# A change to a kernel

A Trainium2 kernel in raw Bass. Each change is traced through the code before it is run; then its result is given, and at the end why.

## The inputs

From the reference program:

~~~python
kernel_name = 'mk_hybrid_d2_jaxref_r8_af8f7c'
~~~

The reference program's inputs, by name, type and shape:

~~~text
L0_attn_a_x: float32 [4, 1024, 128]
L0_attn_a_W_in: float32 [512, 128]
L0_attn_a_conv_w: float32 [256, 4]
L0_attn_a_conv_b: float32 [256]
L0_attn_a_W_xproj: float32 [33, 256]
L0_attn_a_A_log: float32 [16]
L0_attn_a_D_param: float32 [256]
L0_attn_a_W_out: float32 [128, 256]
L0_attn_b_qkv_weight: float32 [384, 128]
L0_attn_b_proj_weight: float32 [128, 128]
L0_attn_b_proj_bias: float32 [128]
L0_ffn_router_W: float32 [128, 15]
L0_ffn_router_b: float32 [15]
L0_ffn_sW1: float32 [128, 128]
L0_ffn_sb1: float32 [128]
L0_ffn_sW2: float32 [128, 128]
L0_ffn_sb2: float32 [128]
L0_ffn_eW1: float32 [15, 128, 128]
L0_ffn_eb1: float32 [15, 128]
L0_ffn_eW2: float32 [15, 128, 128]
L0_ffn_eb2: float32 [15, 128]
L1_attn_a_Wq: float32 [128, 128]
L1_attn_a_Wk: float32 [128, 128]
L1_attn_a_Wv: float32 [128, 128]
L1_attn_a_Wbeta: float32 [64, 128]
L1_attn_a_bbeta: float32 [64]
L1_attn_a_Wmix: float32 [64, 128]
L1_attn_a_bmix: float32 [64]
L1_attn_a_Wout: float32 [128, 128]
L1_attn_a_bout: float32 [128]
L1_attn_a_ln_g: float32 [128]
L1_attn_a_ln_b: float32 [128]
L1_attn_b_W_qkv: float32 [384, 128]
L1_attn_b_b_qkv: float32 [384]
L1_attn_b_W_o: float32 [128, 128]
L1_attn_b_b_o: float32 [128]
L1_ffn_router_W: float32 [128, 15]
L1_ffn_router_b: float32 [15]
L1_ffn_sW1: float32 [128, 128]
L1_ffn_sb1: float32 [128]
L1_ffn_sW2: float32 [128, 128]
L1_ffn_sb2: float32 [128]
L1_ffn_eW1: float32 [15, 128, 128]
L1_ffn_eb1: float32 [15, 128]
L1_ffn_eW2: float32 [15, 128, 128]
L1_ffn_eb2: float32 [15, 128]
~~~

## The kernel

This version passes the check below. Parts that the changes do not touch are left out, as marked.

~~~python
from contextlib import ExitStack
import numpy as np
import concourse.bass as bass
from concourse import mybir
P = 128
BATCH, SEQ = 4, 1024
TILES = BATCH * SEQ // P
TPB = SEQ // P
GT = 4
BLK = GT * P
BLOCKS = TILES // GT
LN_EPS = 1e-5
# ... lines 13 to 19 left out
class Chain:
    def __init__(self, eng, sem, base=0):
        self.eng, self.sem, self.base, self.n = eng, sem, base, 0
    def link(self, ins):
        self.n += 1
        ins.then_inc(self.sem, 1)
        self.eng.wait_ge(self.sem, self.base + self.n)
class Banks:
    def __init__(self, psum):
        self.psum, self.taken = psum, 0
    def take(self, *dims):
        n = int(np.prod(dims)) // BLK
        banks = self.psum[:, self.taken:self.taken + n, :].rearrange("p n k -> p (n k)")
        self.taken += n
        letters = " ".join("abcd"[:len(dims)])
        return banks.rearrange(f"p ({letters}) -> p {letters}", **dict(zip("abcd", dims)))
def wide(col, n):
    return col.unsqueeze(len(col.shape)).to_broadcast(list(col.shape) + [n])
def shape_constants():
    ident = np.eye(P, dtype=np.float32)
# ... lines 40 to 50 left out
    return {
# ... lines 52 to 57 left out
        "mamba": {
            "sum_mid": to_target - before_mid,
            "sum_rest": (same & (t[:, None] > t[None, :])).astype(np.float32),
            "sum_sel": np.concatenate([totals, totals * (t <= middle).astype(np.float32)[:, None]], axis=1),
            "chunk_mask": totals,
            "chunk_causal": to_target,
            "ones_col": np.ones((P, 1), np.float32),
        },
# ... lines 66 to 71 stand in the diff
        "soft": {
            "sel": select_parts(),
            "shift_rows": np.stack([np.zeros(P), t % 32 < 2], axis=1).astype(np.float32),
            "head_rows": (t[:, None] // 32 == np.arange(4)[None, :]).astype(np.float32),
            "causal": later * minus,
        },
    }
def select_parts():
    sel = np.zeros((P, 2, 2, P), np.float32)
# ... lines 81 to 86 left out
class Prenorm:
    def __init__(self, nc, ctx, const, x, name, xt_ps, parities=2):
        self.nc, self.const, self.x = nc, const, x
        def sb(n, shape):
            return ctx.enter_context(nc.sbuf_tensor(f"{name}_{n}", shape, F32))
        def sem(n):
            return nc.alloc_semaphore(f"{name}_{n}")
        self.stats = sb("stats", [P, GT, 6])
        self.mv = sb("mv", [P, GT, 2])
        self.rstd = sb("rstd", [P, GT])
        self.pause = sb("pause", [1, 4])
        self.xn = sb("xn", [P, GT, P])
        self.xt = sb("xt", [P, parities, BLK])
        self.xt_ps = xt_ps
        self.stat_link, self.stats_ready = sem("stat_link"), sem("stats_ready")
        self.rstd_ready, self.xn_ready = sem("rstd_ready"), sem("xn_ready")
        self.xt_ps_ready, self.xt_ready = sem("xt_ps_ready"), sem("xt_ready")
    def statistics(self, dve, q, tile=None):
        self.moments(dve, q, tile)
        self.aggregate(dve, q)
    def moments(self, dve, q, tile=None):
        tile = tile or (lambda j: q * GT + j)
        dve.wait_ge(self.xn_ready, q)
# ... lines 110 to 122 stand in the diff
        self.nc.gpsimd.tensor_tensor(self.rstd[:, :], self.mv[:, :, 1], self.const["minus_half"][:, 0:GT],
                                     ALU.pow).then_inc(self.rstd_ready, 1)
    def scale(self, dve, q, tile=None, xn_used=None, xn_free=None):
        tile = tile or (lambda j: q * GT + j)
        dve.wait_ge(self.rstd_ready, q + 1)
        dve.wait_ge(xn_free if xn_free is not None else self.xt_ps_ready, q)
        if xn_used is not None:
            dve.wait_ge(xn_used, q)
# ... lines 131 to 133 left out
        ins.then_inc(self.xn_ready, 1)
    def transpose(self, pe, q):
        pe.wait_ge(self.xn_ready, q + 1)
        pe.wait_ge(self.xt_ready, q)
        for j in range(GT):
            ins = pe.transpose(self.xt_ps[:, j, :], self.xn[:, j, :], self.const["ident"][:, :])
        ins.then_inc(self.xt_ps_ready, 1)
    def copy(self, act, q, p, xt_used=None):
        act.wait_ge(self.xt_ps_ready, q + 1)
        if xt_used is not None:
            act.wait_ge(*xt_used)
        self.nc.scalar.copy(self.xt[:, p, :], self.xt_ps[:, :, :]).then_inc(self.xt_ready, 1)
NS = 16
SW = 32
DI = 2 * P
HALVES = 2
CONV = 4
CHUNK = 32
CHUNKS = P // CHUNK
# ... lines 153 to 157 left out
STEP_ROWS = 16
def mamba_stage(nc, x, const, w, loaded, name):
    with ExitStack() as ctx:
        def sb(n, shape, dt=F32):
            return ctx.enter_context(nc.sbuf_tensor(f"{name}_{n}", shape, dt))
        def sem(n):
            return nc.alloc_semaphore(f"{name}_{n}")
# ... lines 165 to 172 left out
def mamba_scan(nc, x, const, w, loaded, name, y, gate, xc, flag, coef_dram):
    with ExitStack() as ctx:
        def sb(n, shape, dt=F32):
            return ctx.enter_context(nc.sbuf_tensor(f"{name}_{n}", shape, dt))
        def sem(n):
            return nc.alloc_semaphore(f"{name}_{n}")
        banks = Banks(const["psum"])
        tr_ps = banks.take(GT, P)
        ring_ps = banks.take(2, BATCH, P)
        small_ps = banks.take(BLK)
        g_ps = tr_ps
        y_ps = banks.take(HALVES, BATCH, P)
        u_ps = banks.take(CHUNKS, DI)
        DBL, CUM, REST, SEL = 0, 160, 288, 416
        norm = Prenorm(nc, ctx, const, x, name + "_n", parities=1, xt_ps=tr_ps)
# ... lines 188 to 218 left out
        ring_ready, ring_used = sem("ring_ready"), sem("ring_used")
# ... lines 220 to 225 left out
        hm_ready, y_ready, y_copied = sem("hm_ready"), sem("y_ready"), sem("y_copied")
        link_sem, coef_stored, verdict_ready, sum_ready, flag_ready = (
            sem("link"), sem("coef_stored"), sem("verdict_ready"), sem("sum_ready"), sem("flag_ready"))
        out_coef_ready, conv_link, prep_link = sem("out_coef_ready"), sem("conv_link"), sem("prep_link")
        block = ctx.enter_context(nc.Block())
        RING = 6
        def tiles(eng, scan):
# ... lines 233 to 260 left out
        def _(pe):
            pe.wait_ge(*loaded)
            pe.wait_ge(init_done, 1)
            def project(a, tr_free):
# ... lines 265 to 338 left out
            def project(a):
                norm.copy(act, a, 0)
                for i in range(HALVES):
                    act.wait_ge(ring_ready, RING * a + i + 1)
                    act.wait_ge(halo_done, a)
                    nc.scalar.copy(xp[:, i, :, CONV - 1:], ring_ps[:, i, :, :]).then_inc(ring_used, 1)
                for i in range(HALVES):
                    act.wait_ge(ring_ready, RING * a + 2 + i + 1)
                    nc.scalar.activation(tz[:, i, :, :], ring_ps[:, i, :, :], ACT.Tanh, scale=0.5).then_inc(tz_done, 1)
# ... lines 348 to 354 left out
            def decays(a):
                act.wait_ge(hm_ready, a)
                act.wait_ge(sums_ready, a + 1)
                nc.scalar.activation(e_pos[:, :], small_ps[:, CUM:CUM + P], ACT.Exp)
                nc.scalar.activation(e_neg[:, :], small_ps[:, CUM:CUM + P], ACT.Exp, scale=-1.0)
                nc.scalar.activation(e_rest[:, :], small_ps[:, REST:REST + P], ACT.Exp)
                nc.scalar.activation(coef[:, 2, :], la[:, :, :], ACT.Exp)
                nc.scalar.activation(sel[:, :], small_ps[:, SEL:SEL + 2 * CHUNKS], ACT.Exp).then_inc(exps_done, 1)
# ... lines 363 to 385 left out
        def _(dve):
            dve.wait_ge(*loaded)
            dve.wait_ge(init_done, 1)
            STEPS, PREP_STEPS, CONV_STEPS = 16, 16, HALVES * (CONV - 1)
# ... lines 390 to 533 left out
def mamba_steps(nc, name, y, xc, flag, coef_dram):
    with ExitStack() as ctx:
# ... lines 536 to 540 left out
        step_link = nc.alloc_semaphore(f"{name}_step_link")
# ... lines 542 to 625 left out
def ffn_stage(nc, x, const, w, loaded, name, out=None, fetch=None):
    with ExitStack() as ctx:
        def sb(n, shape, dt=F32):
            return ctx.enter_context(nc.sbuf_tensor(f"{name}_{n}", shape, dt))
        def sem(n):
            return nc.alloc_semaphore(f"{name}_{n}")
        banks = Banks(const["psum"])
        h_ps = banks.take(2, BLK)
        y_ps = banks.take(Y_BANKS, GT, P)
        norm = Prenorm(nc, ctx, const, x, name + "_n", xt_ps=banks.take(GT, P))
# ... lines 636 to 650 left out
        h_ready, relu_done, y_ready, acc_done = sem("h_ready"), sem("relu_done"), sem("y_ready"), sem("acc_done")
# ... lines 652 to 753 left out
            def copy_x(q, p):
                norm.copy(act, q, p)
                nc.scalar.copy(xt_parts[:, p, 0, :], norm.xt_ps[:, :, :]).then_inc(xt_high, 1)
# ... lines 757 to 782 left out
        def _(dve):
            STEPS = 1 + 3 + 3
# ... lines 785 to 858 left out
BPB = BLOCKS // BATCH
def linear_attention_stage(nc, x, const, w, loaded, name):
    with ExitStack() as ctx:
        def sb(n, shape, dt=F32):
            return ctx.enter_context(nc.sbuf_tensor(f"{name}_{n}", shape, dt))
        def sem(n):
            return nc.alloc_semaphore(f"{name}_{n}")
        banks = Banks(const["psum"])
        norm = Prenorm(nc, ctx, const, x, name + "_n", xt_ps=banks.take(GT, P))
# ... lines 868 to 871 left out
        y_ps = banks.take(GT, P)
        RD = P // 4
        qt = sb("qt", [P, BPB, BLK])
        kv = sb("kv", [P, GT, 2 * P + 1])
# ... lines 876 to 882 left out
        nd_ready, ratio_link, ratio_ready = sem("nd_ready"), sem("ratio_link"), sem("ratio_ready")
        rt_ps_ready, rt_ready = sem("rt_ps_ready"), sem("rt_ready")
        y_ready, x_done = sem("y_ready"), sem("x_done")
# ... lines 886 to 900 left out
        def _(pe):
# ... lines 902 to 912 left out
            def state(q):
# ... lines 914 to 967 left out
        def _(act):
            act.wait_ge(one_set, 1)
            def copy_x(q):
                norm.copy(act, q, q % BPB, (q_ready, q - 1) if q >= BPB else None)
            def features(q):
                act.wait_ge(kv_ps_ready, q + 1)
                act.wait_ge(vk_added, q)
                for half in range(2):
                    tiles = slice(half * GT // 2, (half + 1) * GT // 2)
# ... lines 977 to 1001 left out
        def _(dve):
# ... lines 1003 to 1006 left out
            def heads(b):
                dve.wait_ge(vk_added, BPB * (b + 1))
                if b:
                    dve.wait_ge(nd_ready, BPB * b)
# ... lines 1011 to 1013 left out
            def divide(q):
                dve.wait_ge(nd_ready, q + 1)
# ... lines 1016 to 1019 left out
                nc.vector.reciprocal(rden[:, :, :], rden[:, :, :]).then_inc(ratio_link, 1)
# ... lines 1021 to 1026 left out
            def add(q):
                dve.wait_ge(y_ready, q + 1)
                dve.wait_ge(bias_added, q + 1)
                xq = x[:, q * GT:(q + 1) * GT, :]
                nc.vector.tensor_tensor(xq, y_ps[:, :, :], xq, ALU.add).then_inc(x_done, 1)
# ... lines 1032 to 1035 left out
            for q in range(0, BLOCKS, BPB):
# ... lines 1037 to 1042 left out
                    normalise(q + 4)
                add(q)
                if more:
                    heads(q // BPB + 1)
                add(q + 1)
HD4 = 4
RH = P // HD4
DECAYS = 2
# ... lines 1051 to 1059 stand in the diff
            return ctx.enter_context(nc.sbuf_tensor(f"{name}_{n}", shape, dt))
        def sem(n):
# ... lines 1062 to 1121 stand in the diff
                for dst, src in fetch[0]:
                    sp.dma_start(dst, src).then_inc(fetch[1], 16)
# ... lines 1124 to 1370 stand in the diff
                ins.then_inc(z_link, 1)
                dve.wait_ge(z_link, 2 * q + 1)
                nc.vector.memset(norm.pause[:, 0:1], 0.0)
                for j in range(GT):
# ... lines 1375 to 1423 stand in the diff
PROBS = 4
VW = 32
KTS = ((0, 4), (1, 8))
E_STEPS = 2 * sum(n for _, n in KTS)
PV_STEPS = E_STEPS // 2
PV_LAG = 4
def exp_steps():
    return [(qb, kt, pair, kt == 0, kt == n - 1) for qb, n in KTS for kt in range(n) for pair in range(HT // 2)]
# ... lines 1432 to 1434 left out
        for half in range(1 + i // GT):
# ... lines 1436 to 1443 left out
def softmax_events():
    first, second = stack_events(0, 0), stack_events(0, 1)
# ... lines 1446 to 1487 left out
def softmax_stage(nc, x, const, w, loaded, name):
    with ExitStack() as ctx:
        def sb(n, shape, dt=F32):
            return ctx.enter_context(nc.sbuf_tensor(f"{name}_{n}", shape, dt))
        def sem(n):
            return nc.alloc_semaphore(f"{name}_{n}")
        banks = Banks(const["psum"])
# ... lines 1495 to 1498 left out
        norm = Prenorm(nc, ctx, const, x, name + "_n", parities=1, xt_ps=misc_ps)
        xt = norm.xt[:, 0, :]
        sel = sb("sel", [P, HT, 2, 2, P], F32R)
        ident = sb("ident", [P, P], F32R)
# ... lines 1503 to 1512 left out
        shift = sb("shift", [P, BLK])
# ... lines 1514 to 1525 left out
        ESTEPS, MJOBS = exp_steps(), max_jobs()
# ... lines 1527 to 1535 left out
        def own_rows(eng, u, p, done):
            now = slice(p * BLK, (p + 1) * BLK)
# ... lines 1538 to 1544 left out
        def run(event, step):
            for ev in START:
                event(*ev)
            for u in range(UNITS):
                for n in range(E_STEPS):
                    step(u, n)
                    for ev in UNIT_EVENTS[u][n]:
                        event(*ev)
        block = ctx.enter_context(nc.Block())
        @block.gpsimd
        def _(pool):
# ... lines 1556 to 1558 left out
            def event(kind, *at):
# ... lines 1560 to 1566 left out
                if kind == "stat":
# ... lines 1568 to 1570 left out
                    tiles = x[:, q * GT:(q + 1) * GT, :]
# ... lines 1572 to 1755 left out
        def _(dve):
# ... lines 1757 to 1759 left out
            def event(kind, *at):
# ... lines 1761 to 1783 left out
                if kind == "m":
                    u, j = at
                    i, half, width, heads = MJOBS[j]
# ... lines 1787 to 1815 left out
                if kind == "y":
# ... lines 1817 to 1820 left out
                    xq = x[:, q * GT:(q + 1) * GT, :]
# ... lines 1822 to 1827 left out
def hybrid_kernel(nc, arrays, out):
    with ExitStack() as ctx:
# ... lines 1830 to 1849 left out
        const, const_copies = resident("const_")
        const["psum"] = ctx.enter_context(nc.psum_tensor("psum", [P, 8, BLK], F32))
# ... lines 1852 to 1855 left out
        first = [(x[:, :, :], arrays["x"].rearrange("b (t p) c -> p (b t) c", p=P))] + const_copies + mamba_copies
# ... lines 1857 to 1886 left out
def host_layout(a):
    def t(m):
        return np.swapaxes(m, -1, -2)
# ... lines 1890 to 1911 left out
    lin = {"q": t(qkv[:P]), "kv": t(qkv[P:]), "proj": t(a[m + "proj_weight"]), "proj_row": a[m + "proj_bias"][None]}
    m = "L1_attn_a_"
    c = np.arange(P)
    head, swapped = c // HD4, c // HD4 * HD4 + (c + HD4 // 2) % HD4
    rows = [a[m + "Wq"], a[m + "Wq"][swapped], a[m + "Wk"], a[m + "Wk"][swapped]]
    rows += [a[m + "Wv"][head * HD4 + i] for i in range(HD4)]
    rows += [a[m + "Wbeta"][head * DECAYS + i] for i in range(DECAYS)]
    ret = {
# ... lines 1920 to 1926 stand in the diff
    m = "L1_attn_b_"
    qkv, b = a[m + "W_qkv"], a[m + "b_qkv"]
    soft = {
        "qk": np.stack([t(qkv[:P]), t(qkv[P:2 * P])], axis=1), "v": t(qkv[2 * P:]),
        "qk_b": t(b[:2 * P].reshape(2, P)), "v_row": b[None, 2 * P:],
        "o": t(a[m + "W_o"]), "o_row": a[m + "b_o"][None],
    }
# ... lines 1934 to 1940 left out
def kernel(**inputs):
# ... lines 1942 to 1945 left out
    arrays = {n: nc.dram_tensor("in_" + n, v.shape, mybir.dt.from_np(v.dtype), kind="ExternalInput").ap()
# ... lines 1947 to 1951 left out
~~~

## The check

Each version is built for the chip and then run in the instruction-level simulator with its race detector on. The run must end, and the outputs must be finite and agree with the reference within bounds. A version can fail by a data race, a semaphore race, a deadlock, NaN or inf, wrong values, a read of memory that it has not written, or a refusal by the build. The simulator fills memory that was never written with NaN and refuses most reads of bytes that still belong to an earlier tile.

## Change 1, to the kernel above

~~~diff
--- before.py
+++ after.py
@@ -66,6 +66,8 @@
         "ret": {
             "head_sel": np.kron(np.eye(P // 4, dtype=np.float32), np.ones((4, 1), np.float32)),
             "half": np.full((P, 1), 0.5, np.float32),
+            "spread": ((t[:, None, None] // 32 == np.arange(4)[None, :, None])
+                       & (t[:, None, None] % 32 == t[None, None, :] % 32)).astype(np.float32),
             "cos": np.cos(angle),
             "sin": np.sin(angle) * np.where(d < 2, -1, 1).astype(np.float32)[:, None],
         },
@@ -110,13 +112,15 @@
         for j in range(GT):
             ins = self.nc.vector.bn_stats(self.stats[:, j, :], self.x[:, tile(j), :])
         ins.then_inc(self.stat_link, 1)
-    def aggregate(self, dve, q):
+    def aggregate(self, dve, q, negate=False):
         dve.wait_ge(self.stat_link, 2 * q + 1)
         self.nc.vector.memset(self.pause[:, 0:1], 0.0)
         for j in range(GT):
             ins = self.nc.vector.bn_aggr(self.mv[:, j, :], self.stats[:, j, :])
         ins.then_inc(self.stat_link, 1)
         dve.wait_ge(self.stat_link, 2 * q + 2)
+        if negate:
+            self.nc.vector.tensor_scalar(self.mv[:, :, 0], self.mv[:, :, 0], -1.0, None, ALU.mult)
         self.nc.vector.tensor_scalar_add(self.mv[:, :, 1], self.mv[:, :, 1], LN_EPS).then_inc(self.stats_ready, 1)
     def invert(self, pool, q):
         pool.wait_ge(self.stats_ready, q + 1)
@@ -1051,9 +1055,15 @@
 BETA_MIN, BETA_MAX = 0.85, 0.9995
 DEN_EPS = 1e-6
 STATES = HD4 + 1
-POOL_STATES = ((1, 2), (1,))
 W_V, W_BETA = 4, 8
-RING = 8
+JOBS = (0, 1, 2, 3, W_BETA, W_BETA + 1, W_V, W_V + 1, W_V + 2, W_V + 3)
+RING_BANKS = 3
+KEPT = 4
+def read_by_tanh(n):
+    return JOBS[n % len(JOBS)] >= W_BETA
+def readers_up_to(n):
+    tanh = sum(read_by_tanh(k) for k in range(n + 1))
+    return tanh if read_by_tanh(n) else n + 1 - tanh
 def retention_stage(nc, x, const, w, loaded, name, fetch=None):
     with ExitStack() as ctx:
         def sb(n, shape, dt=F32):
@@ -1062,60 +1072,50 @@
             return nc.alloc_semaphore(f"{name}_{n}")
         banks = Banks(const["psum"])
         norm = Prenorm(nc, ctx, const, x, name + "_n", xt_ps=banks.take(GT, P))
-        ring_ps = banks.take(2, BLK)
-        beta_ps = banks.take(BLK)
-        num_ps = banks.take(DECAYS, GT, HD4, RH)
-        den_ps = banks.take(4, GT, RH)
+        ring_ps = banks.take(RING_BANKS, BLK)
+        num_ps = banks.take(DECAYS, BLK)
+        small_ps = banks.take(4, P)
         y_ps = banks.take(GT, P)
-        mix_ps = beta_ps[:, 0:GT * RH].rearrange("p (t h) -> p t h", t=GT)
+        den_ps, mix_ps = small_ps[:, 0:DECAYS, :], small_ps[:, DECAYS, :]
         mix_w = sb("mix_w", [P, RH])
-        mix_b = sb("mix_b", [1, RH])
+        half_mix_b = sb("half_mix_b", [P, 1])
         half_b = sb("half_b", [P, DECAYS])
+        eps = sb("eps", [P, 1])
+        shift = sb("shift", [P, GT])
         rope_a = sb("rope_a", [P, 2, BLK])
         rope_b = sb("rope_b", [P, 2, BLK])
         rot = sb("rot", [P, 2, BLK])
         ex = sb("ex", [P, 2, BLK])
         th = sb("th", [P, DECAYS, BLK])
-        mix_th = sb("mix_th", [P, GT, RH])
+        mix_th = sb("mix_th", [P, P])
         phi = sb("phi", [P, 2, 2, BLK])
         kv = sb("kv", [P, 2, HD4, BLK])
         beta = sb("beta", [P, 2, DECAYS, BLK])
-        mix = sb("mix", [P, 2, DECAYS, GT, RH])
+        mix = sb("mix", [P, 2, DECAYS, P])
         state = sb("state", [P, DECAYS, STATES, BLK])
-        carry = sb("carry", [P, DECAYS, STATES])
-        rd = sb("rd", [P, DECAYS, GT, RH])
-        ym = sb("ym", [P, DECAYS, GT, HD4, RH])
-        ytok = sb("ytok", [P, GT, P])
-        yt = sb("yt", [P, BLK])
-        res = sb("res", [P, TILES, P])
+        prod = sb("prod", [P, STATES, BLK])
+        num = sb("num", [P, DECAYS, BLK])
+        rd = sb("rd", [P, DECAYS, P])
+        ym = sb("ym", [P, DECAYS, BLK])
+        res = sb("res", [P, KEPT, GT, P])
         z = sb("z", [P, GT, P])
         zn = sb("zn", [P, GT, P])
         z_stats = sb("z_stats", [P, GT, 6])
         z_mv = sb("z_mv", [P, GT, 2])
         z_rstd = sb("z_rstd", [P, GT])
-        weights_ready, res_ready = sem("weights_ready"), sem("res_ready")
-        ring_ready, ring_used = sem("ring_ready"), sem("ring_used")
-        beta_ps_ready, tanh_done, beta_ready, clipped = sem("beta_ps_ready"), sem("tanh_done"), sem("beta_ready"), sem("clipped")
+        z_shift = sb("z_shift", [P, GT])
+        weights_ready, shift_ready, res_ready = sem("weights_ready"), sem("shift_ready"), sem("res_ready")
+        ring_ready, ring_used, tanh_done = sem("ring_ready"), sem("ring_used"), sem("tanh_done")
+        beta_ready, clipped = sem("beta_ready"), sem("clipped")
         mix_ps_ready, mix_tanh_done, mix_ready = sem("mix_ps_ready"), sem("mix_tanh_done"), sem("mix_ready")
         rot_ready, neg_done, exp_done, phi_ready = sem("rot_ready"), sem("neg_done"), sem("exp_done"), sem("phi_ready")
-        scanned, carried, prod_dve, prod_pool = sem("scanned"), sem("carried"), sem("prod_dve"), sem("prod_pool")
-        nd_ready, den_used, div_link = sem("nd_ready"), sem("den_used"), sem("div_link")
-        ytok_ready, yt_ps_ready, yt_ready, y_ready = sem("ytok_ready"), sem("yt_ps_ready"), sem("yt_ready"), sem("y_ready")
-        z_ready, z_link, z_stats_ready, z_rstd_ready = sem("z_ready"), sem("z_link"), sem("z_stats_ready"), sem("z_rstd_ready")
-        zn_link, setup_link, x_done = sem("zn_link"), sem("setup_link"), sem("x_done")
+        scanned, den_prod, num_prod = sem("scanned"), sem("den_prod"), sem("num_prod")
+        den_ready, num_ready, num_copied, den_copied = sem("den_ready"), sem("num_ready"), sem("num_copied"), sem("den_copied")
+        inverted, rd_ready, spread_ready, ym_ready = sem("inverted"), sem("rd_ready"), sem("spread_ready"), sem("ym_ready")
+        y_ready, z_ready, z_link, z_stats_ready = sem("y_ready"), sem("z_ready"), sem("z_link"), sem("z_stats_ready")
+        z_rstd_ready, z_shift_ready, zn_ready = sem("z_rstd_ready"), sem("z_shift_ready"), sem("zn_ready")
+        gained, x_done = sem("gained"), sem("x_done")
         block = ctx.enter_context(nc.Block())
-        def exists(q):
-            return not isinstance(q, int) or 0 <= q < BLOCKS
-        def run(eng, prologue, iteration, epilogue):
-            prologue()
-            iteration(0, 0)
-            iteration(1, 1)
-            with eng.Fori(1, BATCH - 1) as b:
-                iteration(BPB * b, 0)
-                iteration(BPB * b + 1, 1)
-            iteration(BLOCKS - 2, 0)
-            iteration(BLOCKS - 1, 1)
-            epilogue()
         if fetch is not None:
             @block.sync
             def _(sp):
@@ -1124,247 +1124,287 @@
         @block.gpsimd
         def _(pool):
             pool.wait_ge(*loaded)
+            def invert(q):
+                norm.invert(pool, q)
+                pool.wait_ge(norm.rstd_ready, q + 1)
+                nc.gpsimd.tensor_tensor(shift[:, :], norm.mv[:, :, 0], norm.rstd[:, :], ALU.mult).then_inc(shift_ready, 1)
             def rotate(a):
+                pool.wait_ge(phi_ready, a)
                 for i in range(2):
-                    pool.wait_ge(ring_used, RING * a + 2 * i + 2)
-                    pool.wait_ge(phi_ready, a)
+                    pool.wait_ge(ring_used, readers_up_to(len(JOBS) * a + 2 * i + 1))
                     nc.gpsimd.tensor_tensor(rot[:, i, :], rope_a[:, i, :], rope_b[:, i, :], ALU.add)\
                         .then_inc(rot_ready, 1)
-            def products(q, p, m):
-                pool.wait_ge(carried, DECAYS * q + m + 1)
-                for s in POOL_STATES[m]:
-                    st = state[:, m, s, :]
-                    ins = nc.gpsimd.tensor_tensor(st, st, phi[:, p, 0, :], ALU.mult)
-                ins.then_inc(prod_pool, 1)
+            def keep(a):
+                pool.wait_ge(norm.xn_ready, a + 1)
+                if a >= KEPT:
+                    pool.wait_ge(z_ready, a - KEPT + 1)
+                row = [P, GT, P]
+                tiles = slice(a * GT, (a + 1) * GT)
+                nc.gpsimd.tensor_tensor(res[:, a % KEPT, :, :], norm.xn[:, :, :],
+                                        w["out_bias"][:, :].unsqueeze(1).to_broadcast(row), ALU.add)
+                nc.gpsimd.tensor_tensor(x[:, tiles, :], x[:, tiles, :], w["ln_b"][:, :].unsqueeze(1).to_broadcast(row),
+                                        ALU.add).then_inc(res_ready, 1)
             def z_power(q):
                 pool.wait_ge(z_stats_ready, q + 1)
                 nc.gpsimd.tensor_tensor(z_rstd[:, :], z_mv[:, :, 1], const["minus_half"][:, 0:GT],
                                         ALU.pow).then_inc(z_rstd_ready, 1)
-            def keep(a):
-                tiles = bass.ds(a * GT, GT)
-                pool.wait_ge(norm.xn_ready, a + 1)
-                row = [P, GT, P]
-                nc.gpsimd.tensor_tensor(res[:, tiles, :], norm.xn[:, :, :], w["out_bias"][:, :].unsqueeze(1).to_broadcast(row),
-                                        ALU.add)
-                nc.gpsimd.tensor_tensor(x[:, tiles, :], x[:, tiles, :], w["ln_b"][:, :].unsqueeze(1).to_broadcast(row),
-                                        ALU.add).then_inc(res_ready, 1)
-            def prologue():
-                norm.invert(pool, 0)
-                rotate(0)
-                keep(0)
-                norm.invert(pool, 1)
-                keep(1)
-            def iteration(q, p):
-                if exists(q + 2):
-                    norm.invert(pool, q + 2)
-                if exists(q + 1):
-                    rotate(q + 1)
-                products(q, p, 0)
-                if exists(q - 1):
-                    z_power(q - 1)
-                products(q, p, 1)
-                if exists(q + 2):
-                    keep(q + 2)
-            run(pool, prologue, iteration, lambda: z_power(BLOCKS - 1))
+                pool.wait_ge(z_rstd_ready, q + 1)
+                nc.gpsimd.tensor_tensor(z_shift[:, :], z_mv[:, :, 0], z_rstd[:, :], ALU.mult).then_inc(z_shift_ready, 1)
+            invert(0)
+            keep(0)
+            invert(1)
+            rotate(0)
+            keep(1)
+            for i in range(BLOCKS):
+                if i + 2 < BLOCKS:
+                    invert(i + 2)
+                if i + 1 < BLOCKS:
+                    rotate(i + 1)
+                if i + 2 < BLOCKS:
+                    keep(i + 2)
+                if i:
+                    z_power(i - 1)
+            z_power(BLOCKS - 1)
         @block.tensor
         def _(pe):
             pe.wait_ge(*loaded)
             pe.wait_ge(weights_ready, 3)
-            def ring(a, p, which):
+            def tokens(q):
+                norm.transpose(pe, q)
+            def ring(a, which):
+                pe.wait_ge(norm.xt_ready, a + 1)
                 for i in which:
-                    pe.wait_ge(ring_used, RING * a + max(i - 1, 0))
-                    pe.matmul(ring_ps[:, i % 2, :], w["w"][:, i, :], norm.xt[:, p, :], start=True, stop=True)\
-                        .then_inc(ring_ready, 1)
-            def decay(a, p, i):
-                pe.wait_ge(mix_tanh_done, a)
-                pe.wait_ge(tanh_done, DECAYS * a + i)
-                pe.matmul(beta_ps[:, :], w["w"][:, W_BETA + i, :], norm.xt[:, p, :], start=True, stop=True)\
-                    .then_inc(beta_ps_ready, 1)
-            def mix_logits(a, p):
-                pe.wait_ge(tanh_done, DECAYS * (a + 1))
+                    n = len(JOBS) * a + i
+                    if n >= RING_BANKS:
+                        last = n - RING_BANKS
+                        pe.wait_ge(tanh_done if read_by_tanh(last) else ring_used, readers_up_to(last))
+                    pe.matmul(ring_ps[:, n % RING_BANKS, :], w["w"][:, JOBS[i], :], norm.xt[:, a % 2, :],
+                              start=True, stop=True).then_inc(ring_ready, 1)
+            def mix_logits(a):
+                if a:
+                    pe.wait_ge(mix_tanh_done, a)
                 for j in range(GT):
-                    pe.matmul(mix_ps[:, j, :], norm.xt[:, p, j * P:(j + 1) * P], mix_w[:, :], start=True, stop=False)
-                    ins = pe.matmul(mix_ps[:, j, :], const["ones"][0:1, 0:P], mix_b[:, :], start=False, stop=True)
+                    ins = pe.matmul(mix_ps[RH * j:RH * (j + 1), :], mix_w[:, :], norm.xt[:, a % 2, j * P:(j + 1) * P],
+                                    start=True, stop=True, skip_group_check=True, tile_position=(0, RH * j))
                 ins.then_inc(mix_ps_ready, 1)
             def sums(q, m):
-                pe.wait_ge(prod_dve, DECAYS * q + m + 1)
-                pe.wait_ge(prod_pool, DECAYS * q + m + 1)
-                pe.wait_ge(ytok_ready, q)
+                n = DECAYS * q + m
+                pe.wait_ge(den_prod, n + 1)
+                if q and m == 0:
+                    pe.wait_ge(den_copied, q)
                 for j in range(GT):
-                    cols = slice(j * P, (j + 1) * P)
-                    pe.matmul(den_ps[:, m, j, :], state[:, m, 0, cols], w["head_sel"][:, :], start=True, stop=True)
-                    for c in range(HD4):
-                        ins = pe.matmul(num_ps[:, m, j, c, :], state[:, m, 1 + c, cols], w["head_sel"][:, :],
+                    ins = pe.matmul(den_ps[RH * j:RH * (j + 1), m, :], w["head_sel"][:, :], prod[:, 0, j * P:(j + 1) * P],
+                                    start=True, stop=True, skip_group_check=True, tile_position=(0, RH * j))
+                ins.then_inc(den_ready, 1)
+                pe.wait_ge(num_prod, n + 1)
+                if q:
+                    pe.wait_ge(ym_ready, n - 1)
+                for c in range(HD4):
+                    ins = pe.matmul(num_ps[RH * c:RH * (c + 1), m, :], w["head_sel"][:, :], prod[:, 1 + c, :],
+                                    start=True, stop=True, skip_group_check=True, tile_position=(0, RH * c))
+                ins.then_inc(num_ready, 1)
+            def spread(q):
+                pe.wait_ge(rd_ready, q + 1)
+                for m in range(DECAYS):
+                    pe.wait_ge(num_copied, DECAYS * q + m + 1)
+                    for j in range(GT):
+                        ins = pe.matmul(num_ps[:, m, j * P:(j + 1) * P], w["spread"][:, j, :], rd[:, m, :],
                                         start=True, stop=True)
-                ins.then_inc(nd_ready, 1)
-            def transpose_y(q):
-                pe.wait_ge(ytok_ready, q + 1)
-                pe.wait_ge(z_ready, q)
+                    ins.then_inc(spread_ready, 1)
+            def project(q):
+                pe.wait_ge(ym_ready, DECAYS * (q + 1))
+                if q:
+                    pe.wait_ge(z_ready, q)
                 for j in range(GT):
-                    ins = pe.transpose(y_ps[:, j, :], ytok[:, j, :], const["ident"][:, :])
-                ins.then_inc(yt_ps_ready, 1)
-            def project(q):
-                pe.wait_ge(yt_ready, q + 1)
-                for j in range(GT):
-                    ins = pe.matmul(y_ps[:, j, :], yt[:, j * P:(j + 1) * P], w["out"][:, :], start=True, stop=True)
+                    for m in range(DECAYS):
+                        ins = pe.matmul(y_ps[:, j, :], ym[:, m, j * P:(j + 1) * P], w["out"][:, :],
+                                        start=(m == 0), stop=(m == DECAYS - 1))
                 ins.then_inc(y_ready, 1)
-            def prologue():
-                norm.transpose(pe, 0)
-                pe.wait_ge(norm.xt_ready, 1)
-                ring(0, 0, range(4))
-                decay(0, 0, 0)
-                decay(0, 0, 1)
-                mix_logits(0, 0)
-                ring(0, 0, range(4, RING))
-                norm.transpose(pe, 1)
-            def iteration(q, p):
-                more = exists(q + 1)
-                if more:
-                    pe.wait_ge(norm.xt_ready, q + 2)
-                    ring(q + 1, 1 - p, (0, 1))
-                    decay(q + 1, 1 - p, 0)
-                if exists(q - 1):
-                    transpose_y(q - 1)
-                if more:
-                    ring(q + 1, 1 - p, (2, 3))
-                    decay(q + 1, 1 - p, 1)
-                if exists(q - 1):
-                    project(q - 1)
-                if more:
-                    mix_logits(q + 1, 1 - p)
-                sums(q, 0)
-                if exists(q + 2):
-                    norm.transpose(pe, q + 2)
-                if more:
-                    ring(q + 1, 1 - p, range(4, RING))
-                sums(q, 1)
-            def epilogue():
-                transpose_y(BLOCKS - 1)
-                project(BLOCKS - 1)
-            run(pe, prologue, iteration, epilogue)
+            tokens(0)
+            ring(0, range(6))
+            mix_logits(0)
+            ring(0, (6, 7, 8))
+            tokens(1)
+            ring(0, (9,))
+            ring(1, (0, 1, 2))
+            for i in range(BLOCKS):
+                if i + 1 < BLOCKS:
+                    ring(i + 1, (3, 4, 5))
+                if i:
+                    project(i - 1)
+                if i + 1 < BLOCKS:
+                    ring(i + 1, (6, 7, 8))
+                    mix_logits(i + 1)
+                sums(i, 0)
+                if i + 2 < BLOCKS:
+                    tokens(i + 2)
+                if i + 1 < BLOCKS:
+                    ring(i + 1, (9,))
+                if i + 2 < BLOCKS:
+                    ring(i + 2, (0, 1, 2))
+                sums(i, 1)
+                spread(i)
+            project(BLOCKS - 1)
         @block.scalar
         def _(act):
             act.wait_ge(*loaded)
             act.wait_ge(weights_ready, 3)
-            def tanh(a, i):
-                act.wait_ge(beta_ps_ready, DECAYS * a + i + 1)
-                act.wait_ge(beta_ready, a)
-                nc.scalar.activation(th[:, i, :], beta_ps[:, :], ACT.Tanh, bias=half_b[:, i:i + 1],
-                                     scale=0.5).then_inc(tanh_done, 1)
-            def sigmoids(a, p, first=False):
-                act.wait_ge(mix_ps_ready, a + 1)
-                nc.scalar.activation(mix_th[:, :, :], mix_ps[:, :, :], ACT.Tanh, scale=0.5).then_inc(mix_tanh_done, 1)
+            def scale(q):
+                act.wait_ge(shift_ready, q + 1)
+                if q:
+                    act.wait_ge(norm.xt_ps_ready, q)
+                    act.wait_ge(res_ready, q)
+                for j in range(GT):
+                    ins = nc.scalar.activation(norm.xn[:, j, :], x[:, q * GT + j, :], ACT.Identity,
+                                               scale=norm.rstd[:, j:j + 1], bias=shift[:, j:j + 1])
+                ins.then_inc(norm.xn_ready, 1)
+            def decays(a):
+                for i in range(DECAYS):
+                    act.wait_ge(ring_ready, len(JOBS) * a + 4 + i + 1)
+                    if a:
+                        act.wait_ge(beta_ready, a)
+                    nc.scalar.activation(th[:, i, :], ring_ps[:, (len(JOBS) * a + 4 + i) % RING_BANKS, :], ACT.Tanh,
+                                         bias=half_b[:, i:i + 1], scale=0.5).then_inc(tanh_done, 1)
                 act.wait_ge(tanh_done, DECAYS * (a + 1))
-                if not first:
-                    act.wait_ge(carried, DECAYS * (a - 1))
-                nc.scalar.activation(beta[:, p, :, :], th[:, :, :], ACT.Identity, bias=w["half"][:, :], scale=0.5)\
+                if a >= 2:
+                    act.wait_ge(scanned, DECAYS * (a - 1))
+                nc.scalar.activation(beta[:, a % 2, :, :], th[:, :, :], ACT.Identity, bias=w["half"][:, :], scale=0.5)\
                     .then_inc(beta_ready, 1)
-                act.wait_ge(mix_tanh_done, a + 1)
-                if not first:
-                    act.wait_ge(ytok_ready, a - 1)
-                nc.scalar.activation(mix[:, p, 0, :, :], mix_th[:, :, :], ACT.Identity, bias=w["half"][:, :], scale=0.5)
-                nc.scalar.activation(mix[:, p, 1, :, :], mix_th[:, :, :], ACT.Identity, bias=w["half"][:, :], scale=-0.5)\
-                    .then_inc(mix_ready, 1)
             def exponentials(a):
-                act.wait_ge(phi_ready, a)
+                if a:
+                    act.wait_ge(phi_ready, a)
                 for i in range(2):
                     act.wait_ge(rot_ready, 2 * a + i + 1)
                     nc.scalar.activation(ex[:, i, :], rot[:, i, :], ACT.Relu, scale=-1.0).then_inc(neg_done, 1)
                 act.wait_ge(neg_done, 2 * a + 2)
                 nc.scalar.activation(ex[:, :, :], ex[:, :, :], ACT.Exp, scale=-1.0).then_inc(exp_done, 1)
-            def copy_yt(q):
-                act.wait_ge(yt_ps_ready, q + 1)
-                act.wait_ge(y_ready, q)
-                nc.scalar.copy(yt[:, :], y_ps[:, :, :]).then_inc(yt_ready, 1)
-            def prologue():
-                norm.copy(act, 0, 0)
-                tanh(0, 0)
-                tanh(0, 1)
-                sigmoids(0, 0, first=True)
-                exponentials(0)
-                norm.copy(act, 1, 1)
-            def iteration(q, p):
-                if exists(q + 1):
-                    tanh(q + 1, 0)
-                if exists(q - 1):
-                    copy_yt(q - 1)
-                if exists(q + 1):
-                    tanh(q + 1, 1)
-                    sigmoids(q + 1, 1 - p)
-                    exponentials(q + 1)
-                if exists(q + 2):
-                    norm.copy(act, q + 2, p, (ring_ready, RING * (q + 1)))
-            run(act, prologue, iteration, lambda: copy_yt(BLOCKS - 1))
+            def mixture(a):
+                act.wait_ge(mix_ps_ready, a + 1)
+                if a:
+                    act.wait_ge(mix_ready, a)
+                nc.scalar.activation(mix_th[:, :], mix_ps, ACT.Tanh, bias=half_mix_b[:, :], scale=0.5)\
+                    .then_inc(mix_tanh_done, 1)
+                act.wait_ge(mix_tanh_done, a + 1)
+                if a >= 2:
+                    act.wait_ge(rd_ready, a - 1)
+                nc.scalar.activation(mix[:, a % 2, 0, :], mix_th[:, :], ACT.Identity, bias=w["half"][:, :], scale=0.5)
+                nc.scalar.activation(mix[:, a % 2, 1, :], mix_th[:, :], ACT.Identity, bias=w["half"][:, :], scale=-0.5)\
+                    .then_inc(mix_ready, 1)
+            def copy_num(q, m):
+                n = DECAYS * q + m
+                act.wait_ge(num_ready, n + 1)
+                if q:
+                    act.wait_ge(ym_ready, n - 1)
+                nc.scalar.copy(num[:, m, :], num_ps[:, m, :]).then_inc(num_copied, 1)
+            def copy_den(q):
+                act.wait_ge(den_ready, DECAYS * (q + 1))
+                if q:
+                    act.wait_ge(spread_ready, DECAYS * q)
+                nc.scalar.activation(rd[:, :, :], den_ps, ACT.Identity, bias=eps[:, :]).then_inc(den_copied, 1)
+            def scale_z(q):
+                act.wait_ge(z_shift_ready, q + 1)
+                if q:
+                    act.wait_ge(x_done, q)
+                for j in range(GT):
+                    ins = nc.scalar.activation(zn[:, j, :], z[:, j, :], ACT.Identity,
+                                               scale=z_rstd[:, j:j + 1], bias=z_shift[:, j:j + 1])
+                ins.then_inc(zn_ready, 1)
+            def copy_x(q):
+                norm.copy(act, q, q % 2)
+            scale(0)
+            copy_x(0)
+            scale(1)
+            decays(0)
+            exponentials(0)
+            mixture(0)
+            copy_x(1)
+            for i in range(BLOCKS):
+                if i + 2 < BLOCKS:
+                    scale(i + 2)
+                if i + 1 < BLOCKS:
+                    decays(i + 1)
+                    exponentials(i + 1)
+                    mixture(i + 1)
+                copy_num(i, 0)
+                if i + 2 < BLOCKS:
+                    copy_x(i + 2)
+                if i:
+                    scale_z(i - 1)
+                copy_den(i)
+                copy_num(i, 1)
+            scale_z(BLOCKS - 1)
         @block.vector
         def _(dve):
+            nc.vector.memset(eps[:, :], DEN_EPS)
             dve.wait_ge(*loaded)
             nc.vector.tensor_tensor(mix_w[:, :], w["mix"][:, 0, :], w["mix"][:, 1, :], ALU.subtract).then_inc(weights_ready, 1)
-            nc.vector.tensor_tensor(mix_b[:, :], w["mix_b"][:, 0, :], w["mix_b"][:, 1, :], ALU.subtract)\
+            nc.vector.tensor_scalar(half_mix_b[:, :], w["mix_b"][:, 0:1], w["mix_b"][:, 1:2], 0.5, ALU.subtract, ALU.mult)\
                 .then_inc(weights_ready, 1)
             nc.vector.tensor_scalar(half_b[:, :], w["b"][:, :], 0.5, None, ALU.mult).then_inc(weights_ready, 1)
-            def rope(a, p):
-                now = slice(p * BLK, (p + 1) * BLK)
+            def statistics(q):
+                norm.moments(dve, q)
+                norm.aggregate(dve, q, negate=True)
+            def rope(a):
+                now = slice(a % 2 * BLK, (a % 2 + 1) * BLK)
+                if a:
+                    dve.wait_ge(rot_ready, 2 * a)
                 for i in range(4):
-                    dve.wait_ge(ring_ready, RING * a + i + 1)
-                    dve.wait_ge(rot_ready, 2 * a)
+                    n = len(JOBS) * a + i
+                    dve.wait_ge(ring_ready, n + 1)
                     dst, table = (rope_a, w["cos"]) if i % 2 == 0 else (rope_b, w["sin"])
-                    nc.vector.tensor_tensor(dst[:, i // 2, :], ring_ps[:, i % 2, :], table[:, now], ALU.mult)\
+                    nc.vector.tensor_tensor(dst[:, i // 2, :], ring_ps[:, n % RING_BANKS, :], table[:, now], ALU.mult)\
                         .then_inc(ring_used, 1)
-            def features(a, p, first=False):
+            def features(a):
+                p = a % 2
                 dve.wait_ge(beta_ready, a + 1)
                 nc.vector.tensor_scalar(beta[:, p, :, :], beta[:, p, :, :], BETA_MIN, BETA_MAX, ALU.max, ALU.min)\
                     .then_inc(clipped, 1)
                 dve.wait_ge(exp_done, a + 1)
-                if not first:
-                    dve.wait_ge(prod_pool, DECAYS * (a - 1))
                 nc.vector.scalar_tensor_tensor(phi[:, p, :, :], rot[:, :, :], 0.0, ex[:, :, :], ALU.max, ALU.add)\
                     .then_inc(phi_ready, 1)
-            def key_values(a, p):
                 dve.wait_ge(phi_ready, a + 1)
                 for c in range(HD4):
-                    dve.wait_ge(ring_ready, RING * a + W_V + c + 1)
-                    nc.vector.tensor_tensor(kv[:, p, c, :], ring_ps[:, c % 2, :], phi[:, p, 1, :], ALU.mult)\
+                    n = len(JOBS) * a + 6 + c
+                    dve.wait_ge(ring_ready, n + 1)
+                    nc.vector.tensor_tensor(kv[:, p, c, :], ring_ps[:, n % RING_BANKS, :], phi[:, p, 1, :], ALU.mult)\
                         .then_inc(ring_used, 1)
-            def scans(q, p, m):
-                n = DECAYS * q + m
-                if m == 0:
-                    dve.wait_ge(ring_used, RING * (q + 1))
-                    dve.wait_ge(clipped, q + 1)
-                    dve.wait_ge(nd_ready, DECAYS * q)
+            def scans(q, m):
+                p, n = q % 2, DECAYS * q + m
+                dve.wait_ge(clipped, q + 1)
+                dve.wait_ge(ring_used, readers_up_to(len(JOBS) * (q + 1) - 1))
+                if p:
+                    dve.wait_ge(scanned, n - 1)
                 for s in range(STATES):
                     ins = nc.vector.tensor_tensor_scan(
                         state[:, m, s, :], beta[:, p, m, :], phi[:, p, 1, :] if s == 0 else kv[:, p, s - 1, :],
-                        0.0 if p == 0 else carry[:, m, s:s + 1], ALU.mult, ALU.add)
+                        state[:, m, s, BLK - 1:BLK] if p else 0.0, ALU.mult, ALU.add)
                 ins.then_inc(scanned, 1)
                 dve.wait_ge(scanned, n + 1)
-                nc.vector.tensor_copy(carry[:, m, :], state[:, m, :, BLK - 1]).then_inc(carried, 1)
-                dve.wait_ge(carried, n + 1)
+                if n:
+                    dve.wait_ge(num_ready, n)
                 for s in range(STATES):
-                    if s in POOL_STATES[m]:
-                        continue
-                    st = state[:, m, s, :]
-                    ins = nc.vector.tensor_tensor(st, st, phi[:, p, 0, :], ALU.mult)
-                ins.then_inc(prod_dve, 1)
-            def divide(q, p):
-                dve.wait_ge(nd_ready, DECAYS * (q + 1))
-                chain = Chain(dve, div_link, 3 * q)
-                nc.vector.tensor_scalar_add(rd[:, :, :, :], den_ps[:, 0:DECAYS, :, :], DEN_EPS).then_inc(den_used, 1)
-                dve.wait_ge(den_used, q + 1)
-                chain.link(nc.vector.reciprocal(rd[:, :, :, :], rd[:, :, :, :]))
+                    ins = nc.vector.tensor_tensor(prod[:, s, :], state[:, m, s, :], phi[:, p, 0, :], ALU.mult)
+                    if s == 0:
+                        ins.then_inc(den_prod, 1)
+                ins.then_inc(num_prod, 1)
+            def invert(q):
+                dve.wait_ge(den_copied, q + 1)
+                nc.vector.reciprocal(rd[:, :, :], rd[:, :, :]).then_inc(inverted, 1)
+                dve.wait_ge(inverted, q + 1)
                 dve.wait_ge(mix_ready, q + 1)
-                chain.link(nc.vector.tensor_tensor(rd[:, :, :, :], rd[:, :, :, :], mix[:, p, :, :, :], ALU.mult))
+                nc.vector.tensor_tensor(rd[:, :, :], rd[:, :, :], mix[:, q % 2, :, :], ALU.mult).then_inc(rd_ready, 1)
+            def divide(q):
+                if q:
+                    dve.wait_ge(y_ready, q)
                 for m in range(DECAYS):
-                    ins = nc.vector.tensor_tensor(ym[:, m, :, :, :], num_ps[:, m, :, :, :],
-                                                  rd[:, m, :, :].unsqueeze(2).to_broadcast([P, GT, HD4, RH]), ALU.mult)
-                chain.link(ins)
-                dve.wait_ge(yt_ps_ready, q)
-                y0, y1 = (ym[:, m, :, :, :].rearrange("p t c h -> p t (c h)") for m in range(DECAYS))
-                nc.vector.tensor_tensor(ytok[:, :, :], y0, y1, ALU.add).then_inc(ytok_ready, 1)
+                    dve.wait_ge(spread_ready, DECAYS * q + m + 1)
+                    nc.vector.tensor_tensor(ym[:, m, :], num_ps[:, m, :], num[:, m, :], ALU.mult).then_inc(ym_ready, 1)
             def add_residual(q):
                 dve.wait_ge(res_ready, q + 1)
                 dve.wait_ge(y_ready, q + 1)
-                nc.vector.tensor_tensor(z[:, :, :], y_ps[:, :, :], res[:, bass.ds(q * GT, GT), :], ALU.add)\
-                    .then_inc(z_ready, 1)
+                if q:
+                    dve.wait_ge(zn_ready, q)
+                nc.vector.tensor_tensor(z[:, :, :], y_ps[:, :, :], res[:, q % KEPT, :, :], ALU.add).then_inc(z_ready, 1)
                 dve.wait_ge(z_ready, q + 1)
                 for j in range(GT):
                     ins = nc.vector.bn_stats(z_stats[:, j, :], z[:, j, :])
@@ -1375,49 +1415,38 @@
                     ins = nc.vector.bn_aggr(z_mv[:, j, :], z_stats[:, j, :])
                 ins.then_inc(z_link, 1)
                 dve.wait_ge(z_link, 2 * q + 2)
+                nc.vector.tensor_scalar(z_mv[:, :, 0], z_mv[:, :, 0], -1.0, None, ALU.mult)
                 nc.vector.tensor_scalar_add(z_mv[:, :, 1], z_mv[:, :, 1], LN_EPS).then_inc(z_stats_ready, 1)
             def finish(q):
-                dve.wait_ge(z_rstd_ready, q + 1)
-                chain = Chain(dve, zn_link, 2 * q)
-                for j in range(GT):
-                    ins = nc.vector.tensor_scalar(zn[:, j, :], z[:, j, :], z_mv[:, j, 0:1], z_rstd[:, j:j + 1],
-                                                  ALU.subtract, ALU.mult)
-                chain.link(ins)
-                chain.link(nc.vector.tensor_tensor(zn[:, :, :], zn[:, :, :],
-                                                   w["ln_g"][:, :].unsqueeze(1).to_broadcast([P, GT, P]), ALU.mult))
-                xq = x[:, bass.ds(q * GT, GT), :]
+                dve.wait_ge(zn_ready, q + 1)
+                nc.vector.tensor_tensor(zn[:, :, :], zn[:, :, :], w["ln_g"][:, :].unsqueeze(1).to_broadcast([P, GT, P]),
+                                        ALU.mult).then_inc(gained, 1)
+                dve.wait_ge(gained, q + 1)
+                xq = x[:, q * GT:(q + 1) * GT, :]
                 nc.vector.tensor_tensor(xq, xq, zn[:, :, :], ALU.add).then_inc(x_done, 1)
-                dve.wait_ge(x_done, q + 1)
-            def prologue():
-                norm.statistics(dve, 0)
-                norm.scale(dve, 0)
-                rope(0, 0)
-                features(0, 0, first=True)
-                key_values(0, 0)
-                norm.statistics(dve, 1)
-                norm.scale(dve, 1, xn_used=res_ready)
-            def iteration(q, p):
-                if exists(q + 2):
-                    norm.statistics(dve, q + 2)
-                if exists(q + 1):
-                    rope(q + 1, 1 - p)
-                scans(q, p, 0)
-                if exists(q - 1):
-                    add_residual(q - 1)
-                if exists(q + 2):
-                    norm.scale(dve, q + 2, xn_used=res_ready)
-                scans(q, p, 1)
-                if exists(q + 1):
-                    features(q + 1, 1 - p)
-                if exists(q + 1):
-                    key_values(q + 1, 1 - p)
-                if exists(q - 1):
-                    finish(q - 1)
-                divide(q, p)
-            def epilogue():
-                add_residual(BLOCKS - 1)
-                finish(BLOCKS - 1)
-            run(dve, prologue, iteration, epilogue)
+            statistics(0)
+            statistics(1)
+            rope(0)
+            features(0)
+            for i in range(BLOCKS):
+                if i + 2 < BLOCKS:
+                    statistics(i + 2)
+                if i + 1 < BLOCKS:
+                    rope(i + 1)
+                if i:
+                    divide(i - 1)
+                scans(i, 0)
+                if i:
+                    add_residual(i - 1)
+                if i + 1 < BLOCKS:
+                    features(i + 1)
+                scans(i, 1)
+                if i:
+                    finish(i - 1)
+                invert(i)
+            divide(BLOCKS - 1)
+            add_residual(BLOCKS - 1)
+            finish(BLOCKS - 1)
 HEADS, HD = 16, 8
 HT = 4
 UNITS = BATCH * HT
@@ -1920,7 +1949,7 @@
         "w": np.stack([t(r) for r in rows], axis=1),
         "b": a[m + "bbeta"].reshape(RH, DECAYS)[head],
         "mix": a[m + "Wmix"].reshape(RH, DECAYS, P).transpose(2, 1, 0),
-        "mix_b": t(a[m + "bmix"].reshape(1, RH, DECAYS)),
+        "mix_b": np.tile(a[m + "bmix"].reshape(RH, DECAYS), (GT, 1)),
         "out": t(a[m + "Wout"]).reshape(RH, HD4, P).transpose(1, 0, 2).reshape(P, P), "out_bias": a[m + "bout"][None],
         "ln_g": a[m + "ln_g"][None], "ln_b": a[m + "ln_b"][None],
     }
~~~

### Trace

1. The diff, hunk by hunk.
 - Constants: `"spread"` [128,4,128] joins `"ret"`.
 - `Prenorm.aggregate`: `negate` flips `mv[:, :, 0]`.
 - Header: `JOBS`, `RING_BANKS = 3`, `KEPT = 4`, `readers_up_to`.
 - Buffers: ring 3 banks, `num_ps` 2, `small_ps` 1 (den and mix), `y_ps` 1; new `prod`, `num`, `shift`, `z_shift`, `eps`; `res` cut to 4 blocks; new semaphores.
 - Pool: `invert` also makes `shift`; `keep` rotates over 4 slots; products removed.
 - PE: ring over 3 banks, column-tiled mix, den and num matmuls, `spread`, a two-term `project`.
 - ACT: takes the scaling of `xn` and `zn`, and the PSUM copies.
 - DVE: `state` carries itself; `invert`, `divide`, `finish` are rebuilt.
 - Host: `mix_b` becomes [128,2].

2. PSUM count: 1 (xt) + 3 + 2 + 1 + 1 = 8 banks, exactly the tensor `[P, 8, BLK]`. SBUF: `prod` +10240, `num` +4096, `spread` +2048, `res` −8192, `ytok` and `yt` −4096, giving about +4 KiB. The stage total depends on omitted residents, so no sum can be formed.

3. Does the negated mean reach Pool? The negate comes before the `tensor_scalar_add` that increments `stats_ready`, on the strict-FIFO Vector queue, and touches a different column. Pool waits `stats_ready`, then `rstd_ready`, before `shift`. `moments` for q waits `xn_ready` q, so mv, rstd and shift of q−1 have been consumed. x·rstd + (−mean)·rstd is the norm. Closed.

4. `xn` is single-buffered. ACT `scale(q)` waits `xt_ps_ready` q and `res_ready` q, covering both readers. `keep(a)` changes x only after `xn_ready` a+1. Its slot a%4 waits `z_ready` a−3: at a=4 that is 1, the read of slot 0. Closed.

5. Ring counters. Jobs 4 and 5 are read by tanh, the rest by DVE: 8 `ring_used` and 2 `tanh_done` per block. n=3 waits `ring_used` 1; n=7 has last=4 and waits `tanh_done` 1; n=9 has last=6 and waits `ring_used` 5; n=13 has last=10 and waits 9. Each matches its reader. Pool `rotate(0)` waits 2 and 4. `scans(q)` waits 8(q+1). ACT's bank `(10a+4+i) % 3` equals PE's. Closed.

6. `copy_x(i+2)` has no `xt_used`. Its `xt_ps_ready` i+3 comes from `tokens(i+2)`, which PE issues after every `ring(i)` and `mix_logits(i)`. The Trainium skill (TensorE page) states that matmuls complete in program order. That line closes it.

7. Deadlock, prologue. DVE `statistics(1)` needs `xn_ready` 1 from ACT `scale(0)`, which needs only Pool `invert(0)`. ACT `scale(1)` needs `shift_ready` 2, `xt_ps_ready` 1, `res_ready` 1: all reachable. `copy_x(1)` needs `tokens(1)`, behind ring n=8, which needs `tanh_done` 2 from `decays(0)`, earlier on ACT. PE n=9 needs `features(0)`'s first read, which needs `exp_done` 1. Closed.

8. Trip i=1. PE n=23 needs `rope(2)`'s first read; `project(0)` needs `ym_ready` 2, from `divide(0)` after `rope(2)`, whose last ring n=23 is already issued. n=27 needs `decays(2)` with `scanned` 2, done at i=0. `sums(1,0)` needs `den_prod` 3, `den_copied` 1, `ym_ready` 1. `copy_x(3)` follows `tokens(3)`; ring(3) waits it. `scale_z(0)` needs `z_power(0)`, after `keep(3)` and `add_residual(0)`. `sums(1,1)` needs `scans(1,1)`, ahead of `finish(0)`. `copy_den(1)` then frees `invert(1)` and `spread(1)`. No cycle.

9. Last trip, i=7: no look-ahead. `copy_den(7)` waits `den_ready` 16, `spread(7)` waits `rd_ready` 8, `divide(7)` waits `y_ready` 7, `project(7)` waits `ym_ready` 16. All are produced.

10. Is the carry right? At q=1, m=0, n=2: `scanned` ≥ 1 covers scan 0, which wrote `state[:, 0]`. At q=3, m=1, n=7: ≥ 6 covers scan 5. Even q starts at 0.0, matching BPB=2. The initial comes from the last element of the output, written last, as a pointer scalar loaded up front. `prod` is overwritten after `num_ready` n, covering the den and num matmuls of n−1.

11. `num_ps[m]` cycle: sums writes after `ym_ready` n−1, the divide of the same m in q−1; ACT copies; spread overwrites after `num_copied` 2q+m+1; DVE reads after `spread_ready`. `num` is overwritten under the same `ym_ready` n−1. `ym` waits `y_ready` q. `rd` is overwritten after `spread_ready` 2q. `mix` parity waits `rd_ready` a−1. Each DVE instruction has one PSUM tensor input. Closed.

12. Values. den and mix lie at partition 32j+h, column token-in-tile. `spread` for j gives `out[p] = rd[32j + p%32]`; num lies at 32c+h, so p%32 is the head. `out` rows are ordered (c, h). `np.tile` of `bmix` gives row 32j+h. tanh(0.5·d + 0.5·(b0−b1)) matches the sigmoid. `project` sums the two decays with `start=(m == 0)`, each j finishing before the next opens. Outputs start at 32j with `tile_position=(0, RH * j)`, as the skill requires. How the loader treats `mix_b` is omitted.

13. `eps` is set before DVE's three `weights_ready` increments; ACT waits 3. `zn` is rewritten after `x_done` q; `z` after `zn_ready` q, which also frees `z_mv`, `z_rstd` and `z_shift`. Closed.

14. Do den and mix collide in the shared bank? Bytes are disjoint, but the skill's PSUM page counts bank × quadrant. `mix_logits(i+2)` against `copy_den(i)`: `spread(i)` waits `rd_ready` i+1, after `den_copied` i+1; ordered. `sums(i,1)` against `mixture(i+1)`: `ring(i+2)` between them waits `xt_ready` i+3, later on ACT; ordered. `sums(i,0)` against the tanh of `mixture(i+1)`: PE waits `den_prod` 2i+1 and `den_copied` i, and neither follows `mix_tanh_done` i+2. Unordered.

15. Would it overlap in time? After `rope(i+1)`, DVE runs two multiplies, five 512-wide scans and one product before `den_prod`. ACT needs Pool's two adds, two Relus and one Exp, then a 128-wide tanh. The tanh tends to come first, by a modest margin, but no semaphore holds it.

16. Forecast: bytes, counts and math close, and a pass is the likelier result. The riskiest new byte-level access is the `num_ps` overwrite by `spread`, closed by `pe.wait_ge(num_copied, DECAYS * q + m + 1)`. The remaining danger is the den/mix bank sharing at `sums(i,0)`: a possible bank conflict, if the detector demands order per bank. Unseen space and loader lines come after it.

Verdict before the run: it passes the check (chance of passing: 66 in 100).

### Result

The version failed with a data race.

~~~text
PsumBankConflict: PSUM bank conflict (core 0): PE WRITE(psum) and the earlier Activation READ(psum) both use PSUM bank 6, partitions 0-31, and nothing orders them: the earlier instruction is Activation instruction #531 and engine PE is only synchronized with Activation instructions through #526.
Prior Instruction I-7561 : ACT Activation wait:S[ret_mix_ready]>=1 out=[dt.float32@ret_mix_th_set:[[128, 128], [1, 128]]] in=[dt.float32@psum_set+3328:[[4096, 128], [1, 128]], dt.float32@ret_half_mix_b_set:[[1, 128], [1, 1]], 0.5, 0] func=ActivationFunctionType.Tanh  update:S[ret_mix_tanh_done]++1
Current Instruction I-6940 :  PE Matmult wait:S[ret_den_prod]>=1 out=[dt.float32@psum_set+3072:[[4096, 32], [1, 128]]] in=[dt.float32@ret_prod_set:[[2560, 128], [1, 128]], dt.float32@s_ret_head_sel_set:[[32, 128], [1, 32]]] start_tensor_calc=True stop_tensor_calc=True tile_size=(128, 32) tile_position=(0, 0) 
~~~

## Trying a fix

Step 14 found it: in bank 6, `sums(0, 0)` writes `den_ps` at offset 3072 behind `den_prod` 1, while the Tanh of `mixture(1)` reads `mix_ps` at 3328. PE knows Activation only through #526; the read is #531. The den write must wait for `mix_tanh_done`.

~~~diff
--- before.py
+++ after.py
@@ -1191,6 +1191,8 @@
                 n = DECAYS * q + m
                 pe.wait_ge(den_prod, n + 1)
-                if q and m == 0:
-                    pe.wait_ge(den_copied, q)
+                if m == 0:
+                    pe.wait_ge(mix_tanh_done, min(q + 2, BLOCKS))
+                    if q:
+                        pe.wait_ge(den_copied, q)
                 for j in range(GT):
                     ins = pe.matmul(den_ps[RH * j:RH * (j + 1), m, :], w["head_sel"][:, :], prod[:, 0, j * P:(j + 1) * P],
~~~

Each `sums(q, 0)` now follows the Tanh of `mixture(q + 1)`, and `sums(q, 1)` follows in PE order. The cap gives 8 at the last block. That Tanh needs `mix_logits(q + 1)` and `rope(q + 1)`, both issued before the den products, so no cycle appears. The other accesses to banks 4 to 7 look ordered. Left-out loader lines, or a second fault that the conflict hid, remain the risk; a pass is the likelier result. Chance of passing: 83 in 100.

The patched version passed the check.

The run confirms that the patched version passes; it was not run on a chip. The patch cures the fault: each den write now has semaphore order after the Tanh that reads the same bank. The cause's "must wait for `mix_tanh_done`" is too narrow: `mix_ready` at the same count also follows that Tanh and would supply the order. The wait could also stand on DVE, before the product that increments `den_prod` in `scans(q, 0)`, since PE waits for that count; neither alternative was run.

## Why change 1 failed

The deciding rule, from the message and the Trainium skill's PSUM page, is order per bank and 32-partition quadrant, not per byte. Before the change `den_ps` had a bank of its own and `mix_ps` lay in the bank of `beta_ps`, so this pair never shared one. On a chip an overlapping TensorE write and ScalarE read raises `PSUM_COLLISION` and can corrupt the read. Whether they overlap on a chip was not run.

The trace in hindsight. Step 14 found the pair exactly ("Unordered"). Steps 15 and 16 then discounted it: "The tanh tends to come first, by a modest margin, but no semaphore holds it", and "a pass is the likelier result", "if the detector demands order per bank". The check runs a race detector, and the skill tells authors to guard PSUM by bank × quadrant with a semaphore, so a timing margin was no defence. The finding should have set the forecast to a failure by a data race. Step 15 also counts two multiplies of `divide(i - 1)`, which stands under `if i:` and is absent at i=0, the trip that failed.

Step 14 also closes too much. It orders `sums(i,1)` against `mixture(i+1)` by `ring(i+2)`, but that call stands under `if i + 2 < BLOCKS`. At i=6 it is absent, and neither `den_prod` 14 nor PE's earlier waits follow `mixture(7)`'s Tanh. No run reported this gap; the patched version closes it too, since `sums(6, 0)` waits for `mix_tanh_done` 8. Step 8 ties n=27 to `scanned` 2, but n=27 waits only for the first Tanh of `decays(2)`, which comes before that function's wait on `scanned`; the absence of a cycle is not affected.

To carry over. When a change packs two PSUM results into one bank on shared 32-partition quadrants, every TensorE write to either needs an order, carried by semaphores, with every ScalarE or VectorE access to the other, on each trip including the first and last ones, where guarded calls vanish. Once such a pair is found unordered, an estimated time margin does not close it.
